# A change to a kernel

A Trainium2 kernel in raw Bass. Each change is traced through the code before it is run; then its result is given, and at the end why.

## The inputs

The reference program's inputs, by name, type and shape:

~~~text
x: float32 [8, 100, 512]
ctx_2048: float32 [8, 361, 512]
g_xattn: float32 [1]
g_ffn: float32 [1]
L0_xattn_Wq: float32 [512, 512]
L0_xattn_bq: float32 [512]
L0_xattn_Wkv: float32 [512, 1024]
L0_xattn_bkv: float32 [1024]
L0_xattn_Wp: float32 [512, 512]
L0_xattn_bp: float32 [512]
L0_ffn_Wg: float32 [16, 512]
L0_ffn_W1: float32 [16, 352, 512]
L0_ffn_W3: float32 [16, 352, 512]
L0_ffn_W2: float32 [16, 512, 352]
L0_ffn_Ws1: float32 [704, 512]
L0_ffn_Ws3: float32 [704, 512]
L0_ffn_Ws2: float32 [512, 704]
~~~

## The kernel

This version passes the check below. Parts that the changes do not touch are left out, as marked.

~~~python
import math
from contextlib import ExitStack
import concourse.bass as bass
from concourse import mybir
def gated_xattn_moe_kernel(
    nc: bass.Bass,
    x: bass.AP,
    ctx_t: bass.AP,
    g_xattn: bass.AP,
    g_ffn: bass.AP,
    wq: bass.AP,
    bq: bass.AP,
    wkv: bass.AP,
    bkv: bass.AP,
    wp: bass.AP,
    bp: bass.AP,
    wg_t: bass.AP,
    w_up: bass.AP,
    w_down: bass.AP,
    out: bass.AP,
):
    f32, bf16, i16 = mybir.dt.float32, mybir.dt.bfloat16, mybir.dt.int16
    u8, u16 = mybir.dt.uint8, mybir.dt.uint16
    ALU, ACT, AX = mybir.AluOpType, mybir.ActivationFunctionType, mybir.AxisListType
    P = 128
    NTOK, D = x.shape
    DC = D // P
    NKEY = ctx_t.shape[2]
    H, HD = 16, 32
    HG = P // HD
    NG = H // HG
    T = (NTOK + P - 1) // P
    TAIL = NTOK - (T - 1) * P
    KT = (NKEY + P - 1) // P
    KPAD = KT * P
    PAIRS = NKEY // 2
    PC = (PAIRS + P - 1) // P
    PPAD = PC * P
    VPAD = 2 * PPAD
    E = wg_t.shape[2]
    EX = w_up.shape[0]
    INTER = w_up.shape[2] // (2 * DC)
    IC = w_down.shape[2] // D
    IW = [min(P, INTER - P * c) for c in range(IC)]
    EG, TOPG, TOPK = 4, 2, 4
    SHARED = EX - E
    MAXT = (NTOK * TOPK - E) // P + E + 1
    MINT = NTOK * TOPK // P
    SU = SHARED * T
    PRE = 9
    POST = SU - PRE
    def shared_step(u):
        if u < PRE - T:
            return 0, u
        return (1, u - (PRE - T)) if u < PRE else (0, u - T)
    ADDED = [0, 4, 10, 16, 4 * T]
    POS_STEP = 3
    POS, TOT = 0, T * E
    LN_EPS = 1e-5
    QSCALE = 1.0 / math.sqrt(HD)
    LOG255 = math.log(255.0)
    BANK = 512
    NB = 3
    BLOCK_W = [PAIRS // NB + (1 if i < PAIRS % NB else 0) for i in range(NB)]
    BLOCK_A = [sum(BLOCK_W[:i]) for i in range(NB)]
    MAX_SPANS, MAX_BANK = [[(0, 0), (1, 0)], [(0, 1)], [(0, 2), (1, 1)], [(1, 2)]], [0, 2]
    EXP_SPANS, EXP_BANK = [[(0, i), (1, i)] for i in range(NB)], [3, 5]
    NM, NE, OUT_BANK = len(MAX_SPANS), len(EXP_SPANS), 7
    ctx = ExitStack()
    with ctx:
        def sb(name, shape, dt):
            return ctx.enter_context(nc.sbuf_tensor(name, shape, dt))
        def sem(name):
            return ctx.enter_context(nc.semaphore(name))
        key_parts = nc.dram_tensor("key_parts", [KPAD, H * P], bf16, kind="Internal").ap()
        expert_in = nc.dram_tensor("expert_in", [(MAXT + 1) * P, D], f32, kind="Internal").ap()
        expert_out = nc.dram_tensor("expert_out", [(MAXT + 1) * P, D], f32, kind="Internal").ap()
        ZEROED = [(expert_in, a) for a in range(MAXT + 1)]
        ZEROED += [(expert_out, a) for a in range(MINT, MAXT + 1)]
        arena_a = sb("arena_a", [P, DC * KPAD + 3 * DC * D], f32)
        arena_b = sb("arena_b", [P, 4608], f32)
        x_sb = sb("x_sb", [P, T, D], f32)
        bias_rows = sb("bias_rows", [P, 3, D], f32)
        bv_col = sb("bv_col", [P, NG], f32)
        xt = sb("xt", [P, T * D], f32)
        q_t = sb("q_t", [P, H, T * P], bf16)
        v_q = sb("v_q", [P, 2 * PC, D], bf16)
# ... lines 88 to 92 left out
        ident = sb("ident", [P, P], f32)
# ... lines 94 to 145 left out
        before = sb("before", [P, E, E], f32)
        before_g = sb("before_g", [P, EG, EG], f32)
        ps = ctx.enter_context(nc.psum_tensor("ps", [P, 8, BANK], f32))
# ... lines 149 to 151 left out
        def bf_view(a, cols):
            return arena_a[:, a:a + cols // 2].bitcast(bf16)
# ... lines 154 to 157 left out
        NK = len(k_t)
# ... lines 159 to 161 left out
        def p_room(words):
            at[0] += words
            return arena_a[:, at[0] - words:at[0]]
        p_u8 = [p_room(PPAD // 2).bitcast(u8) for _ in range(NP8)]
        pt_u8 = [p_room(PPAD // 2).bitcast(u8) for _ in range(NT8)]
        p_t = [p_room(PPAD).bitcast(bf16).rearrange("p (c q) -> p c q", q=P) for _ in range(NPT)]
        UPC, DNC = 2 * DC * INTER, IC * D
        SLOT = UPC + DNC
        RING = 3
        def slot_for(n):
            return 0 if n == 0 else 1 + (n - 1) % RING
        x_rows = xt[:, 0:2 * D].rearrange("p (b d) -> p b d", b=2)
        xe_t = xt[:, 2 * D:4 * D].rearrange("p (b k q) -> p b k q", b=2, k=DC)
        y_rows = xt[:, 4 * D:6 * D].rearrange("p (b d) -> p b d", b=2)
        xn = arena_b[:, 0:T * D].rearrange("p (t d) -> p t d", t=T)
        v_f = arena_b[:, 0:KPAD]
        v_i = arena_b[:, KPAD:KPAD + PPAD].bitcast(i16).rearrange("p (j i) -> p j i", j=2)
        v_b = arena_b[:, KPAD:KPAD + PPAD].bitcast(bf16)
        v_fs = [v_f, xt[:, 0:KPAD]]
        x_t = xt[:, :].rearrange("p (k q) -> p k q", k=DC)
        attn = xt[:, :].rearrange("p (t d) -> p t d", t=T)
        zero_tile = xt[:, KPAD:KPAD + D]
        q_f32 = q_t[:, :, :].rearrange("p h q -> p (h q)").bitcast(f32)
        attn_t = q_f32[:, 0:DC * T * P].rearrange("p (k q) -> p k q", k=DC)
        x2_t = q_f32[:, DC * T * P:2 * DC * T * P].rearrange("p (k q) -> p k q", k=DC)
        y_sb = v_q[:, :, :].rearrange("p c d -> p (c d)").bitcast(f32)[:, 0:T * D].rearrange("p (t d) -> p t d", t=T)
        wp_sb = w_qkv[:, 0, :, :]
        h_act = proj_f
        h_mul = proj_d
        h_t = proj_r
# ... lines 192 to 199 left out
        NGATHER = 8
# ... lines 201 to 203 left out
        CTX_PIECE = 6 * P
# ... lines 205 to 209 left out
        s_xn = sem("normed_ready")
# ... lines 211 to 261 left out
        s_rows = sem("token_rows_ready")
        s_slots = sem("slots_ready")
        s_zero = sem("zeros_ready")
        s_ztile = sem("zero_tile_ready")
        s_xz = sem("expert_in_zeroed")
        s_scat = [sem(f"tokens_scattered_{j}") for j in range(TOPK)]
        s_win = [sem(f"weights_in_{i}") for i in range(RING + 1)]
        s_wready = sem("expert_weights_ready")
        s_xr = [sem("expert_rows_in_0"), sem("expert_rows_in_1")]
        s_xtr = sem("expert_rows_transposes_done")
        s_xec = sem("expert_rows_transposed_copied")
        s_h = sem("up_products_done")
        s_silu = sem("silu_done")
        s_hm = sem("hidden_ready")
        s_htr = sem("hidden_transposes_done")
        s_ht = sem("hidden_transposed_copied")
        s_y = sem("down_product_done")
        s_ya = sem("down_product_read")
        s_ys = [sem("expert_rows_out_0"), sem("expert_rows_out_1")]
# ... lines 281 to 288 left out
        s_sp = sem("sp_waits_passed")
        def rows_in(s, q):
            return 16 * (s // 2 + 1) if isinstance(s, int) else (s - q) * 8 + 16
        NV = (NKEY + BANK - 1) // BANK
        LEAD = 3
        FIRST = 2
        NP = T + KT
        def spread(a, shape):
            return a.unsqueeze(2).to_broadcast(shape)
        GT = HG * (T - 1) + 1
        NTILE = NG * GT
        LAST = (NG - 1) * GT
        HEADWISE = (HG - 2) * (T - 1)
        LAST_PLACES = [(NG - 1, (NG - 1) * HG + i // (T - 1), i % (T - 1)) for i in range(HEADWISE)]
# ... lines 303 to 306 left out
        def tile_place(n):
            if n >= LAST:
                return LAST_PLACES[n - LAST]
            g, r = divmod(n, GT)
            return (g, None, T - 1) if r == GT - 1 else (g, g * HG + r // (T - 1), r % (T - 1))
        COMPLETE = [LAST + LAST_PLACES.index((NG - 1, H - 1, t)) for t in range(T - 1)]
        LAST_TAIL = LAST + LAST_PLACES.index((NG - 1, None, T - 1))
        INV_LAG = 3
        INV_ORDER = sorted([(n, t) for t, n in enumerate(COMPLETE)] + [(LAST_TAIL, None)], key=lambda a: a[0])
        block = ctx.enter_context(nc.Block())
        @block.sync
        def _(sp):
            for t in range(T):
                rows = P if t < T - 1 else TAIL
                if t == T - 1:
                    sp.wait_ge(s_pad, 1)
                sp.dma_start(x_sb[0:rows, t, :], x[t * P:t * P + rows, :]).then_inc(s_x[t], 16)
                if t == FIRST - 1:
                    sp.dma_start(w_qkv[:, 0, :, :], wq.rearrange("(k p) n -> p k n", p=P)).then_inc(s_wq, 16)
# ... lines 326 to 347 left out
            KQ = 4
            KROWS = KPAD // KQ
            def load_key_rows(head, r):
                sp.dma_start_transpose(k_t[head % NK][:, r * KROWS:(r + 1) * KROWS].unsqueeze(1),
                                       key_parts[r * KROWS:(r + 1) * KROWS, head * P:(head + 1) * P]
                                       ).then_inc(s_kt[head % NK], 16)
            def load_keys(head):
                for r in range(KQ):
                    load_key_rows(head, r)
            def transpose_values(g):
                sp.wait_ge(s_vb, g + 1)
                sp.dma_start_transpose(v_q[:, :, g * P:(g + 1) * P], v_b).then_inc(s_vq, 16)
            GROUP_AT = {NV * (g + 1) + LEAD: g for g in range(NG)}
            for kt in range(KT):
                sp.wait_ge(s_parts, kt + 1)
                if kt < 2:
                    sp.wait_ge(s_fourth, kt + 1)
                sp.dma_start(key_parts[kt * P:(kt + 1) * P, :],
                             parts[:, (T + kt) % 2].rearrange("p h g d -> p (h g d)")).then_inc(s_kp[(T + kt) % 2], 16)
                if kt == 0:
                    sp.wait_ge(s_ztile, 1)
                for rows, a in ZEROED[len(ZEROED) * kt // KT:len(ZEROED) * (kt + 1) // KT]:
                    sp.dma_start(rows[a * P:(a + 1) * P, :], zero_tile).then_inc(s_xz, 16)
                if kt in GROUP_AT and kt < KT - 1:
                    transpose_values(GROUP_AT[kt])
            sp.wait_ge(s_kp[T % 2], 16 * ((KT + 1) // 2))
            sp.wait_ge(s_kp[(T + 1) % 2], 16 * (KT // 2))
            sp.wait_ge(s_proj, NP)
            load_keys(0)
            for g in range(NG - 1):
                if NV * (g + 1) + LEAD >= KT - 1:
                    transpose_values(g)
# ... lines 380 to 382 left out
            def transpose_p(n):
                sp.wait_ge(s_exp, NE * (n + 1))
                if n >= NT8:
                    sp.wait_ge(s_conv, n - NT8 + 1)
                sp.dma_start_transpose(pt_u8[n % NT8].bitcast(u16).rearrange("p (c q) -> p c q", q=P),
                                       p_u8[n % NP8].bitcast(u16)).then_inc(s_pt[n % NT8], 16)
            for n in range(NTILE):
                g, head, t = tile_place(n)
# ... lines 391 to 404 left out
            def load_weights(n):
                slot = slot_for(n)
                sp.dma_start(arena_a[:, slot * SLOT:slot * SLOT + UPC], w_up[n]).then_inc(s_win[slot], 16)
                sp.dma_start(arena_a[:, slot * SLOT + UPC:(slot + 1) * SLOT], w_down[n]).then_inc(s_win[slot], 16)
            def weights_ready(n):
                sp.wait_ge(s_win[slot_for(n)], 32 * (1 if n == 0 else (n - 1) // RING + 1))
                sp.sem_inc(s_wready, 1)
# ... lines 412 to 419 left out
            for n in range(4, EX):
# ... lines 421 to 424 left out
                else:
                    if leaves == SHARED:
                        sp.wait_ge(s_slots, 1)
                    e = leaves - SHARED
                    sp.wait_ge(s_y, sp.value_load(end_step[0:1, e:e + 1], min_val=1, max_val=PRE + MAXT))
                    sp.sem_inc(s_sp, 1)
                load_weights(n)
            weights_ready(EX - 2)
            weights_ready(EX - 1)
            for t in range(T):
                rows = P if t < T - 1 else TAIL
                sp.wait_ge(s_store, t + 1)
                sp.dma_start(out[t * P:t * P + rows, :], y_sb[0:rows, t, :]).then_inc(s_done, 16)
            sp.wait_ge(s_done, 16 * T)
        @block.tensor
        def _(pe):
            mm = nc.tensor.matmul
            def transpose_tile(src, t, done, copied, base, bank=0):
                if t >= 2:
                    pe.wait_ge(copied, base + t - 1)
                for k in range(DC):
                    last = nc.tensor.transpose(ps[:, bank + t % 2, k * P:(k + 1) * P],
                                               src[:, t, k * P:(k + 1) * P], ident[:, :])
                last.then_inc(done, 1)
            def project(j):
                if j == 0:
# ... lines 451 to 459 left out
                for k in range(DC):
                    src = x_t[:, k, j * P:(j + 1) * P] if j < T else ctx_sb[:, k, (j - T) * P:(j - T + 1) * P]
                    last = mm(ps[:, 2 + j % 2, :], src, w_qkv[:, 0 if j < T else 1, k, :],
                              start=(k == 0), stop=(k == DC - 1))
                last.then_inc(s_proj, 1)
            pe.wait_ge(s_ident, 1)
            for t in range(T):
                pe.wait_ge(s_xn, t + 1)
                transpose_tile(xn, t, s_tr, s_xt, 0)
                if t in (1, 2):
# ... lines 470 to 472 left out
            def make_values(v):
# ... lines 474 to 481 left out
                for k in range(DC):
                    last = mm(ps[:, 4 + v % 2, 0:w], w_qkv[:, 2, k, g * P:(g + 1) * P],
                              ctx_sb[:, k, c * BANK:c * BANK + w], start=(k == 0), stop=(k == DC - 1))
                last.then_inc(s_vps, 1)
            for kt in range(KT):
                project(T + kt)
# ... lines 488 to 505 left out
            def for_max(n, j):
                if not 0 <= n < NTILE:
                    return
                g, head, t = tile_place(n)
                if t == 0 and j == 0:
                    pe.wait_ge(s_kt[head % NK], 16 * 4 * (head // NK + 1))
                c = NM * n + j
                if c >= 2:
                    pe.wait_ge(s_max, c - 1)
                products(n, MAX_SPANS[j], MAX_BANK[c % 2]).then_inc(s_qa, 1)
            def for_exp(n, j):
                if not 0 <= n < NTILE:
                    return
                c = NE * n + j
                if c >= 2:
                    pe.wait_ge(s_exp, c - 1)
                products(n, EXP_SPANS[j], EXP_BANK[c % 2]).then_inc(s_qb, 1)
            def weigh_values(n):
                if not 0 <= n < NTILE:
                    return
                g, head, t = tile_place(n)
                a, w = (g * P, P) if head is None else (head * HD, HD)
                pe.wait_ge(s_conv, n + 1)
                if n:
                    pe.wait_ge(s_ao, n)
                for c in range(2 * PC):
                    last = mm(ps[:, OUT_BANK, 0:w], p_t[n % NPT][:, c, :], v_q[:, c, a:a + w],
                              start=(c == 0), stop=(c == 2 * PC - 1))
                last.then_inc(s_av, 1)
            pe.wait_ge(s_qt[0], 16 * ((T + 1) // 2))
            pe.wait_ge(s_qt[1], 16 * (T // 2))
# ... lines 537 to 556 left out
            def turn_attention(t):
                if t < T - 1:
                    pe.wait_ge(s_attn, t + 1)
                else:
                    pe.wait_ge(s_tout, 16 * HG)
                transpose_tile(attn, t, s_otr, s_ot, 0)
            def project_out(t):
                pe.wait_ge(s_ot, t + 1)
                if t >= 2:
                    pe.wait_ge(s_x1, t - 1)
                for k in range(DC):
                    last = mm(ps[:, 2 + t % 2, :], attn_t[:, k, t * P:(t + 1) * P], wp_sb[:, k, :],
                              start=(k == 0), stop=(k == DC - 1))
                last.then_inc(s_out, 1)
            def turn_normed(t):
                pe.wait_ge(s_xn, T + t + 1)
                transpose_tile(xn, t, s_tr, s_xt, T, 5)
            def route(r):
                pe.wait_ge(s_xt, T + r + 1)
                for k in range(DC):
                    last = mm(ps[:, 4, r * E:(r + 1) * E], x2_t[:, k, r * P:(r + 1) * P], wg_sb[:, k, :],
                              start=(k == 0), stop=(k == DC - 1))
                return last
# ... lines 580 to 610 left out
            def positions():
                pe.wait_ge(s_sel, 1)
                flat = lambda a: a.rearrange("p t e -> p (t e)")
                mm(ps[:, 0, POS:POS + T * E], upper[:, :], flat(sel[:, :, :]), start=True, stop=False)
                mm(ps[:, 0, POS:POS + T * E], ones[:, :], flat(sel_before[:, :, :]), start=False, stop=True)
                mm(ps[:, 0, TOT:TOT + E], ones[:, :], sel_total[:, :], start=True, stop=True).then_inc(s_pos, 1)
            def up(src, col, q, w):
                for k in range(DC):
                    last = mm(ps[:, 1 + 2 * q + w, 0:INTER], src(k),
                              arena_a[:, bass.ds(col + (w * DC + k) * INTER, INTER)],
                              start=(k == 0), stop=(k == DC - 1))
                return last
            def transpose_hidden(u, q):
                pe.wait_ge(s_hm, u + 1)
                if not isinstance(u, int) or u >= 1:
                    pe.wait_ge(s_ht, u)
                for c in range(IC):
                    last = nc.tensor.transpose(ps[0:IW[c], 5, c * P:(c + 1) * P],
                                               h_mul[:, q, c * P:c * P + IW[c]], ident[:, :])
                last.then_inc(s_htr, 1)
            def down(u, col, q):
                pe.wait_ge(s_ht, u + 1)
                if not isinstance(u, int) or u >= 2:
                    pe.wait_ge(s_ya, u - 1)
                for c in range(IC):
                    last = mm(ps[:, 6 + q, :], h_t[0:IW[c], q, c * P:(c + 1) * P],
                              arena_a[0:IW[c], bass.ds(col + UPC + c * D, D)], start=(c == 0), stop=(c == IC - 1))
                last.then_inc(s_y, 1)
            def transpose_rows(s, q):
                pe.wait_ge(s_xr[q], rows_in(s, q))
                if not isinstance(s, int) or s >= 1:
                    pe.wait_ge(s_xec, s)
                for k in range(DC):
                    last = nc.tensor.transpose(ps[:, 0, k * P:(k + 1) * P], x_rows[:, q, k * P:(k + 1) * P],
                                               ident[:, :])
                last.then_inc(s_xtr, 1)
            def shared(u, number, t, column_of, column_before):
                q = u % 2
                src = lambda k: x2_t[:, k, t * P:(t + 1) * P]
                if u >= 2:
                    pe.wait_ge(s_hm, number - 1)
                up(src, column_of, q, 0)
                if u:
                    transpose_hidden(number - 1, 1 - q)
                up(src, column_of, q, 1).then_inc(s_h, 1)
                if u:
                    down(number - 1, column_before, 1 - q)
            for u in range(PRE):
                part, t = shared_step(u)
                if u == POS_STEP:
                    positions()
                if u in (0, PRE - T):
                    pe.wait_ge(s_wready, part + 1)
                shared(u, u, t, part * SLOT, shared_step(max(u - 1, 0))[0] * SLOT)
            transpose_rows(0, 0)
            def column(s):
                return pe.value_load(weight_col[0:1, bass.ds(s, 1)], min_val=SLOT, max_val=RING * SLOT)
            def needed(s):
                return pe.value_load(weight_need[0:1, bass.ds(s, 1)], min_val=1, max_val=EX)
            def routed(s, q, col, need, col_before, look_up):
                u = PRE + s
                src = lambda k: xe_t[:, q, k, :]
                pe.wait_ge(s_wready, need)
                pe.wait_ge(s_xec, s + 1)
                pe.wait_ge(s_hm, u - 1)
                b = (PRE + q) % 2
                up(src, col, b, 0)
                found = look_up()
                transpose_hidden(u - 1, 1 - b)
                up(src, col, b, 1).then_inc(s_h, 1)
                transpose_rows(s + 1, 1 - q)
                down(u - 1, col_before, 1 - b)
                return found
            def pair(b, first):
                s0, s1 = b * 2, b * 2 + 1
                before = shared_step(PRE - 1)[0] * SLOT if first else column(s0 - 1)
                c0, need0 = column(s0), needed(s0)
                c1, need1 = routed(s0, 0, c0, need0, before, lambda: (column(s1), needed(s1)))
                routed(s1, 1, c1, need1, c0, lambda: None)
            pe.wait_ge(s_slots, 1)
            pairs = pe.value_load(n_pairs[0:1, 0:1], min_val=(MINT + 1) // 2, max_val=MAXT // 2)
            pair(0, True)
            with pe.Fori(1, pairs) as b:
# ... lines 694 to 700 left out
        def _(act):
            chain = [0]
            def link(ins):
                chain[0] += 1
                ins.then_inc(s_act, 1)
                act.wait_ge(s_act, chain[0])
            def copy_transposed(t, done, count, copied, dst, bank=0):
                act.wait_ge(done, count + t + 1)
                src = ps[:, bank + t % 2, :].rearrange("p (k q) -> p k q", k=DC)
                nc.scalar.copy(dst[:, :, t * P:(t + 1) * P], src).then_inc(copied, 1)
            def root(n, t):
                act.wait_ge(s_var, (n - 1) * T + t + 1)
                nc.scalar.activation(std[:, t:t + 1], std[:, t:t + 1], ACT.Sqrt).then_inc(s_std, 1)
            def spread_query(j):
                act.wait_ge(s_qint, j + 1)
                if j >= 2:
                    act.wait_ge(s_qt[j % 2], 16 * (j // 2))
                nc.scalar.copy(parts[:, j % 2].rearrange("p h g d -> p g h d"),
                               proj_i[:, j % 2, :].rearrange("p (h d) -> p h d", h=H).unsqueeze(1)
                               .to_broadcast([P, HG, H, HD])).then_inc(s_qi, 1)
# ... lines 721 to 733 left out
            def copy_values(v):
                g, c = divmod(v, NV)
                w = min(BANK, NKEY - c * BANK)
                act.wait_ge(s_vps, v + 1)
                if c == 0 and g >= 2:
                    act.wait_ge(s_vi, g - 1)
                nc.scalar.activation(v_fs[g % 2][:, c * BANK:c * BANK + w], ps[:, 4 + v % 2, 0:w], ACT.Identity,
                                     bias=bv_col[:, g:g + 1]).then_inc(s_vf, 1)
            act.wait_ge(s_small, 16 * 7)
            for kt in range(KT):
                j = T + kt
                act.wait_ge(s_kd, kt + 1)
                if kt < 2:
                    act.wait_ge(s_qt[j % 2], 16 * ((T + 1 - j % 2) // 2))
                else:
                    act.wait_ge(s_kp[j % 2], 16 * (kt // 2))
                nc.scalar.copy(parts[:, j % 2, :, 0, :], proj_d[:, j % 2, :].rearrange("p (h d) -> p h d", h=H)
                               ).then_inc(s_hi, 1)
                if kt > LEAD:
                    copy_values(kt - LEAD - 1)
                act.wait_ge(s_rest, kt + 1)
                nc.scalar.copy(parts[:, j % 2, :, 1, :], proj_r[:, j % 2, :].rearrange("p (h d) -> p h d", h=H)
                               ).then_inc(s_mid, 1)
            for v in range(KT - LEAD - 1, NG * NV):
                copy_values(v)
            act.wait_ge(s_small, 16 * 7)
            nc.scalar.activation(gates[:, :], gates[:, :], ACT.Tanh).then_inc(s_gate, 1)
            def exps(n):
                g, head, t = tile_place(n)
                step_of, sums = ((tail_step[:, g:g + 1], tail_sums[:, g, :]) if head is None else
                                 (q_step[:, head, t:t + 1], exp_sums[:, head, t, :]))
                act.wait_ge(s_bias, n + 1)
                if n >= NP8:
                    act.wait_ge(s_pt[(n - NP8) % NT8], 16 * ((n - NP8) // NT8 + 1))
                for j in range(NE):
                    a, w = BLOCK_A[j], BLOCK_W[j]
                    act.wait_ge(s_qb, NE * n + j + 1)
                    bank = EXP_BANK[(NE * n + j) % 2]
                    halves = p_u8[n % NP8].rearrange("p (i j) -> p j i", j=2)
# ... lines 773 to 775 left out
            def keep_output(n):
                g, head, t = tile_place(n)
                act.wait_ge(s_av, n + 1)
                if head is not None:
                    last = nc.scalar.copy(attn[:, t, head * HD:(head + 1) * HD], ps[:, OUT_BANK, 0:HD])
                else:
                    for j in range(HG):
                        own = slice(j * HD, (j + 1) * HD)
                        last = nc.scalar.copy(attn_tail[own, g, :], ps[own, OUT_BANK, own])
                last.then_inc(s_ao, 1)
            act.wait_ge(s_buf, NP8 + 1)
            act.wait_ge(s_tail, 16 * HG)
            for n in range(NTILE):
                exps(n)
                if n == 3:
                    act.wait_ge(s_vi, NG)
                if n >= 3:
                    keep_output(n - 3)
            def copy_attention(t):
                copy_transposed(t, s_otr, 0, s_ot, attn_t)
# ... lines 796 to 803 left out
            for t in range(T + 2):
# ... lines 805 to 808 left out
                else:
                    copy_transposed(t - 2, s_tr, T, s_xt, x2_t, 5)
            act.wait_ge(s_lgc, 1)
            nc.scalar.activation(score[:, :, :], logit[:, :, :], ACT.Exp).then_inc(s_sc, 1)
            def silu(u, q):
                act.wait_ge(s_h, u + 1)
                nc.scalar.activation(h_act[:, q, 0:INTER], ps[:, 1 + 2 * q, 0:INTER], ACT.Silu).then_inc(s_silu, 1)
            def copy_hidden(u, q):
                act.wait_ge(s_htr, u + 1)
                for c in range(IC):
                    last = nc.scalar.copy(h_t[0:IW[c], q, c * P:(c + 1) * P], ps[0:IW[c], 5, c * P:(c + 1) * P])
                last.then_inc(s_ht, 1)
            def copy_rows(s, q):
                act.wait_ge(s_xtr, s + 1)
                nc.scalar.copy(xe_t[:, q, :, :], ps[:, 0, :].rearrange("p (k q) -> p k q", k=DC)).then_inc(s_xec, 1)
            act.wait_ge(s_xz, 16 * len(ZEROED))
            for u in range(PRE):
                if u:
                    copy_hidden(u - 1, (u - 1) % 2)
                silu(u, u % 2)
            copy_rows(0, 0)
            def routed(s, q):
                copy_hidden(PRE + s - 1, (PRE + q + 1) % 2)
                silu(PRE + s, (PRE + q) % 2)
                copy_rows(s + 1, 1 - q)
            act.wait_ge(s_slots, 1)
            pairs = act.value_load(n_pairs[0:1, 0:1], min_val=(MINT + 1) // 2, max_val=MAXT // 2)
            with act.Fori(0, pairs) as b:
                for q in range(2):
                    routed(b * 2 + q, q)
            for u in range(PRE, SU):
                copy_hidden(pairs * 2 + u - 1, (u - 1) % 2)
                silu(pairs * 2 + u, u % 2)
            copy_hidden(pairs * 2 + SU - 1, 1)
        @block.vector
        def _(dve):
            v = nc.vector
            chain = [0]
            def link(ins):
                chain[0] += 1
                ins.then_inc(s_dve, 1)
                dve.wait_ge(s_dve, chain[0])
            def moments(n, t):
                link(v.bn_stats(stats[:, t, :], x_sb[:, t, :]))
                link(v.bn_aggr(mean_var[:, t, :], stats[:, t, :]))
                v.tensor_scalar_add(std[:, t:t + 1], mean_var[:, t, 1:2], LN_EPS).then_inc(s_var, 1)
            def normed(n, t):
                dve.wait_ge(s_std, (n - 1) * T + t + 1)
                link(v.reciprocal(std[:, t:t + 1], std[:, t:t + 1]))
                v.tensor_scalar(xn[:, t, :], x_sb[:, t, :], mean_var[:, t, 0:1],
                                std[:, t:t + 1], ALU.subtract, ALU.mult).then_inc(s_xn, 1)
            def read_projection(j):
                pf = proj_f[:, j % 2, :]
                dve.wait_ge(s_proj, j + 1)
                if j < T:
                    v.scalar_tensor_tensor(pf, ps[:, 2 + j % 2, :], QSCALE, bias_rows[:, 0, :],
                                           ALU.mult, ALU.add).then_inc(s_pf, 1)
                else:
                    v.tensor_tensor(pf, ps[:, 2 + j % 2, :], bias_rows[:, 1, :], ALU.add).then_inc(s_pf, 1)
# ... lines 868 to 880 left out
            def bound_values(v_):
                g, c = divmod(v_, NV)
                w = min(BANK, NKEY - c * BANK)
                vals = v_fs[g % 2]
                dve.wait_ge(s_vf, v_ + 1)
                v.tensor_reduce(v_part[:, c:c + 1], vals[:, c * BANK:c * BANK + w], AX.X, ALU.max,
                                apply_absolute_value=True).then_inc(s_vmax, 1)
# ... lines 888 to 936 left out
            for i in range(NP8):
                v.memset(p_u8[i].bitcast(f32)[:, NKEY // 4:PPAD // 2], 0.0).then_inc(s_buf, 1)
            dve.wait_ge(s_xz, 16 * len(ZEROED))
            v.memset(attn[:, T - 1, :], 0.0).then_inc(s_buf, 1)
            dve.wait_ge(s_buf, NP8 + 1)
# ... lines 942 to 944 left out
            def invert(inv, sums):
                link(v.tensor_reduce(inv, sums, AX.X, ALU.add))
                v.reciprocal(inv, inv).then_inc(s_inv, 1)
            def invert_tile(t):
                dve.wait_ge(s_exp, NE * (COMPLETE[t] + 1))
                invert(inv_sum[:, :, t], exp_sums[:, :, t, :])
            def invert_tails():
                dve.wait_ge(s_exp, NE * (LAST_TAIL + 1))
                invert(tail_inv[:, :], tail_sums[:, :, :])
            def maximum(n, j):
                blocks = MAX_SPANS[j]
                w = BLOCK_W[blocks[0][1]]
                dve.wait_ge(s_qa, NM * n + j + 1)
                bank = MAX_BANK[(NM * n + j) % 2]
                v.tensor_reduce(span_max[:, n % 2, j:j + 1], ps[:, bank:bank + len(blocks), 0:w], AX.XY, ALU.max
                                ).then_inc(s_max, 1)
# ... lines 961 to 992 left out
            def residual(t):
                dve.wait_ge(s_out, t + 1)
                link(v.tensor_tensor(proj_f[:, 0, :], ps[:, 2 + t % 2, :], bias_rows[:, 2, :], ALU.add))
                v.scalar_tensor_tensor(x_sb[:, t, :], proj_f[:, 0, :], gates[:, 0:1], x_sb[:, t, :],
                                       ALU.mult, ALU.add).then_inc(s_x1, 1)
                dve.wait_ge(s_x1, t + 1)
# ... lines 999 to 1008 left out
            def compare(a, n, tmp, eq):
                shape = [P, T, n, n]
                other, own = a.unsqueeze(2).to_broadcast(shape), a.unsqueeze(3).to_broadcast(shape)
                link(v.tensor_tensor(tmp, other, own, ALU.is_gt))
                link(v.tensor_tensor(eq, other, own, ALU.is_equal))
            def ranks(dst, n, mask, tmp, eq):
                link(v.tensor_tensor(eq, eq, mask.unsqueeze(1).to_broadcast([P, T, n, n]), ALU.mult))
                link(v.tensor_tensor(tmp, tmp, eq, ALU.add))
                link(v.tensor_reduce(dst, tmp, AX.X, ALU.add))
# ... lines 1018 to 1037 left out
            def compare_experts():
                compare(logit[:, :, :], E, rank_tmp, rank_eq)
            def rank_experts():
                ranks(rank[:, :, :], E, before[:, :, :], rank_tmp, rank_eq)
            def select():
                link(v.tensor_scalar(sel[:, :, :], rank[:, :, :], TOPK - 0.5, None, ALU.is_lt))
                link(v.tensor_scalar(sel[:, T - 1, :], sel[:, T - 1, :], valid[:, 0:1], None, ALU.mult))
                link(v.memset(sel_before[:, 0, :], 0.0))
                for t in range(1, T):
                    link(v.tensor_tensor(sel_before[:, t, :], sel_before[:, t - 1, :], sel[:, t - 1, :], ALU.add))
                v.tensor_tensor(sel_total[:, :], sel_before[:, T - 1, :], sel[:, T - 1, :], ALU.add).then_inc(s_sel, 1)
            def weigh_ranks():
                for j in range(TOPK):
                    link(v.scalar_tensor_tensor(pick[:, :, :], rank[:, :, :], float(j), score[:, :, :],
                                                ALU.is_equal, ALU.mult))
                    link(v.tensor_reduce(weight_j[:, j, :], pick[:, :, :], AX.X, ALU.add))
# ... lines 1054 to 1076 left out
            def place_weights():
                shape = [P, MAXT, E]
                link(v.tensor_tensor(past[:, :, :], end_tile[:, :].unsqueeze(1).to_broadcast(shape),
                                     tile_no[:, :].unsqueeze(2).to_broadcast(shape), ALU.is_le))
                link(v.tensor_reduce(tile_expert[:, :], past[:, :, :], AX.X, ALU.add))
                link(v.tensor_scalar(tile_expert[:, :], tile_expert[:, :], float(E - 1), None, ALU.min))
                link(v.tensor_scalar(weight_need[:, :], tile_expert[:, :], float(SHARED + 1), None, ALU.add))
                link(v.tensor_scalar(weight_col[:, :], tile_expert[:, :], 1.0 / RING, None, ALU.mult))
                link(v.tensor_scalar(tile_tmp[:, :], weight_col[:, :], -float(RING), float(SHARED), ALU.mult, ALU.add))
                link(v.tensor_tensor(tile_tmp[:, :], tile_tmp[:, :], tile_expert[:, :], ALU.add))
                v.tensor_scalar(weight_col[:, :], tile_tmp[:, :], float(SLOT), None, ALU.mult).then_inc(s_slots, 1)
            def gate(u, q):
                dve.wait_ge(s_silu, u + 1)
                if not isinstance(u, int) or u >= 2:
                    dve.wait_ge(s_htr, u - 1)
                v.tensor_tensor(h_mul[:, q, 0:INTER], ps[:, 2 + 2 * q, 0:INTER], h_act[:, q, 0:INTER],
                                ALU.mult).then_inc(s_hm, 1)
            def keep_shared(u, number):
                part, t = shared_step(u)
                dve.wait_ge(s_y, number + 1)
                if u < PRE and (part == 0 or t >= PRE - T):
                    v.tensor_copy(y_sb[:, t, :], ps[:, 6 + u % 2, :]).then_inc(s_ya, 1)
                else:
                    dve.wait_ge(s_ya, number)
                    v.tensor_tensor(y_sb[:, t, :], ps[:, 6 + u % 2, :], y_sb[:, t, :], ALU.add).then_inc(s_ya, 1)
            def keep_routed(s, q, stored):
                dve.wait_ge(s_y, PRE + s + 1)
                if stored is not None:
                    dve.wait_ge(s_ys[q], stored)
                v.tensor_copy(y_rows[:, q, :], ps[:, 6 + (PRE + q) % 2, :]).then_inc(s_ya, 1)
# ... lines 1107 to 1127 left out
            def keep_pair(b, first):
                gate(PRE + b * 2, PRE % 2)
                keep_routed(b * 2 - 1, 1, None if first else (b - 1) * 16)
                gate(PRE + b * 2 + 1, (PRE + 1) % 2)
                keep_routed(b * 2, 0, b * 16)
# ... lines 1133 to 1135 left out
            def add_gathered(n):
                t, j = divmod(n, TOPK)
                rows = P if t < T - 1 else TAIL
                dve.wait_ge(s_gat[n % NGATHER], 16 * (n // NGATHER + 1))
                if j:
                    dve.wait_ge(s_comb, n)
                v.scalar_tensor_tensor(y_sb[0:rows, t, :], gathered[0:rows, n % NGATHER, :],
                                       weight_j[0:rows, j, t:t + 1], y_sb[0:rows, t, :],
                                       ALU.mult, ALU.add).then_inc(s_comb, 1)
            def finish(t, kept):
                rows = P if t < T - 1 else TAIL
                dve.wait_ge(s_comb, (t + 1) * TOPK)
                dve.wait_ge(s_ya, kept)
                v.scalar_tensor_tensor(y_sb[0:rows, t, :], y_sb[0:rows, t, :], gates[0:rows, 1:2],
                                       x_sb[0:rows, t, :], ALU.mult, ALU.add).then_inc(s_store, 1)
            added, finished = 0, 0
            for k in range(POST):
# ... lines 1153 to 1160 left out
                if added < ADDED[k]:
                    dve.wait_ge(s_ya, pairs * 2 + u)
                while added < ADDED[k]:
                    add_gathered(added)
# ... lines 1165 to 1173 left out
        def _(pool):
            p = nc.gpsimd
            p.memset(x_sb[:, T - 1, :], 0.0).then_inc(s_pad, 1)
            p.memset(ctx_sb[:, :, NKEY:KPAD], 0.0).then_inc(s_pool, 1)
            p.memset(ident[:, :], 0.0).then_inc(s_pool, 1)
            pool.wait_ge(s_pool, 2)
            p.affine_select(out=ident[:, :], in_=ident[:, :], compare_op=ALU.not_equal, fill=1.0, base=0,
# ... lines 1181 to 1193 left out
            p.affine_select(out=valid[:, :], in_=ones[:, 0:1], compare_op=ALU.is_gt, fill=0.0, base=TAIL,
                            pattern=[[0, 1]], channel_multiplier=-1).then_inc(s_zero, 1)
            p.iota(iota_i[:, :], [[1, MAXT]], base=0, channel_multiplier=0).then_inc(s_zero, 1)
            pool.wait_ge(s_zero, 2)
            p.tensor_copy(tile_no[:, :], iota_i[:, :]).then_inc(s_zero, 1)
# ... lines 1199 to 1205 left out
            pool.wait_ge(s_proj, T)
            p.memset(zero_tile, 0.0).then_inc(s_ztile, 1)
            for kt in range(KT):
                j = T + kt
# ... lines 1210 to 1221 left out
            def normalise(i, done, t):
                pool.wait_ge(s_inv, i + 1)
                pool.wait_ge(s_ao, done + 1)
                inv = tail_inv[:, :] if t is None else inv_sum[:, :, t]
                p.tensor_scalar(inv, inv, 1e-8, None, ALU.max).then_inc(s_low, 1)
                pool.wait_ge(s_low, i + 1)
                if t is None:
                    p.tensor_tensor(attn_tail, attn_tail, spread(inv, [P, NG, HD]), ALU.mult).then_inc(s_tnorm, 1)
                else:
                    a = attn[:, t, :].rearrange("p (h d) -> p h d", h=H)
                    p.tensor_tensor(a, a, spread(inv, [P, H, HD]), ALU.mult).then_inc(s_attn, 1)
# ... lines 1233 to 1238 left out
                for i, (done, t) in enumerate(INV_ORDER):
                    if n == min(done + 3, max(done, NTILE - 2)):
                        normalise(i, done, t)
                if n == 12:
                    pool.wait_ge(s_wp, 16)
                    pool.wait_ge(s_vi, NG)
                if 12 <= n < 12 + DC:
                    p.tensor_scalar(wp_sb[:, n - 12, :], wp_sb[:, n - 12, :], v_step[:, n - 12:n - 11], None,
                                    ALU.mult).then_inc(s_wps, 1)
            pool.wait_ge(s_rows, 1)
            pool.wait_ge(s_xz, 16 * len(ZEROED))
            for n in range(T * TOPK):
                t, j = divmod(n, TOPK)
                rows = P if t < T - 1 else TAIL
                p.indirect_dma_start(out=expert_in, out_offset=bass.IndirectOffsetOnAxis(ap=slot_i[0:rows, j, t:t + 1], axis=0),
                                     in_=xn[0:rows, t, :], in_offset=None).then_inc(s_scat[j], 16)
            for j in range(TOPK):
                pool.wait_ge(s_scat[j], 16 * T)
            def load_rows(s, q):
                pool.dma_start(x_rows[:, q, :], expert_in[bass.ds(s * P, P), :]).then_inc(s_xr[q], 16)
            def store_rows(s, q):
                pool.wait_ge(s_ya, PRE + s + 1)
                pool.dma_start(expert_out[bass.ds(s * P, P), :], y_rows[:, q, :]).then_inc(s_ys[q], 16)
            load_rows(0, 0)
            load_rows(1, 1)
            pool.wait_ge(s_slots, 1)
            pairs = pool.value_load(n_pairs[0:1, 0:1], min_val=(MINT + 1) // 2, max_val=MAXT // 2)
            def move_pair(b, first):
                for q in range(2):
                    pool.wait_ge(s_xtr, b * 2 + q + 1)
                    load_rows(b * 2 + q + 2, q)
                    if not first:
                        store_rows(b * 2 + q - 2, q)
            move_pair(0, True)
            with pool.Fori(1, pairs) as b:
                move_pair(b, False)
            for q in range(2):
                store_rows(pairs * 2 - 2 + q, q)
            for q in range(2):
                pool.wait_ge(s_ys[q], pairs * 16)
                pool.sem_inc(s_all_out, 1)
            for n in range(T * TOPK):
# ... lines 1281 to 1287 left out
def kernel(**inputs):
# ... lines 1289 to 1292 left out
    P = 128
    a = {k: _np.asarray(v) for k, v in inputs.items()}
    x, ctx = a["x"], a["ctx_2048"]
    D = x.shape[-1]
    DC = D // P
    w1, w3, w2 = a["L0_ffn_W1"], a["L0_ffn_W3"], a["L0_ffn_W2"]
    E, I = w1.shape[:2]
# ... lines 1300 to 1302 left out
    IC = (I + P - 1) // P
    def up(w):
        return w.reshape(-1, I, DC, P).transpose(0, 3, 2, 1)
    def down(w):
        full = _np.zeros((w.shape[0], IC * P, D), w.dtype)
        full[:, :I] = w.transpose(0, 2, 1)
        return full.reshape(-1, IC, P, D).transpose(0, 2, 1, 3)
# ... lines 1310 to 1328 left out
    args = [nc.dram_tensor(f"in_{k}", v.shape, _mybir.dt.from_np(v.dtype), kind="ExternalInput").ap()
            for k, v in laid.items()]
    args.append(nc.dram_tensor("out_0", laid["x"].shape, _mybir.dt.float32, kind="ExternalOutput").ap())
# ... lines 1332 to 1335 left out
~~~

## The check

Each version is built for the chip and then run in the instruction-level simulator with its race detector on. The run must end, and the outputs must be finite and agree with the reference within bounds. A version can fail by a data race, a semaphore race, a deadlock, NaN or inf, wrong values, a read of memory that it has not written, or a refusal by the build. The simulator fills memory that was never written with NaN and refuses most reads of bytes that still belong to an earlier tile. The race detector takes semaphore waits and drains, with what follows from them, as order. Queue order serves between TensorE's matmuls and transposes, except in the row-tile case below; on another engine it does not order a compute instruction's write after an earlier compute instruction's read, whatever the distance. It also counts as data races, when nothing orders them, two engines on one PSUM bank and 32-partition quadrant, reads included; two matmuls from different row tiles of one tiling mode into one bank and quadrant; and two Pool instructions in which different Q7 cores both read or both write the same 16 partitions, the cores being counted from each operand's start partition. A wait on an engine's compute instruction covers its earlier compute instructions. Most reads of SBUF or PSUM bytes last written under another tensor's name are refused, padding included.

## Change 1, to the kernel above

~~~diff
--- before.py
+++ after.py
@@ -73,7 +73,7 @@
         def sem(name):
             return ctx.enter_context(nc.semaphore(name))
         key_parts = nc.dram_tensor("key_parts", [KPAD, H * P], bf16, kind="Internal").ap()
-        expert_in = nc.dram_tensor("expert_in", [(MAXT + 1) * P, D], f32, kind="Internal").ap()
+        expert_in = nc.dram_tensor("expert_in", [(MAXT + 1) * P, 2 * D], u16, kind="Internal").ap()
         expert_out = nc.dram_tensor("expert_out", [(MAXT + 1) * P, D], f32, kind="Internal").ap()
         ZEROED = [(expert_in, a) for a in range(MAXT + 1)]
         ZEROED += [(expert_out, a) for a in range(MINT, MAXT + 1)]
@@ -170,7 +170,8 @@
         RING = 3
         def slot_for(n):
             return 0 if n == 0 else 1 + (n - 1) % RING
-        x_rows = xt[:, 0:2 * D].rearrange("p (b d) -> p b d", b=2)
+        x_rows = xt[:, 0:2 * D].bitcast(u16).rearrange("p (b c) -> p b c", b=2)
+        x_turned = [a.bitcast(u16).rearrange("p (r q) -> p r q", q=P) for a in (xt[:, 6 * D:7 * D], arena_b[:, 8 * D:9 * D])]
         xe_t = xt[:, 2 * D:4 * D].rearrange("p (b k q) -> p b k q", b=2, k=DC)
         y_rows = xt[:, 4 * D:6 * D].rearrange("p (b d) -> p b d", b=2)
         xn = arena_b[:, 0:T * D].rearrange("p (t d) -> p t d", t=T)
@@ -179,6 +180,7 @@
         v_b = arena_b[:, KPAD:KPAD + PPAD].bitcast(bf16)
         v_fs = [v_f, xt[:, 0:KPAD]]
         x_t = xt[:, :].rearrange("p (k q) -> p k q", k=DC)
+        xn_halves = xt[:, :].bitcast(u16).rearrange("p (t h d) -> p t h d", t=T, h=2)
         attn = xt[:, :].rearrange("p (t d) -> p t d", t=T)
         zero_tile = xt[:, KPAD:KPAD + D]
         q_f32 = q_t[:, :, :].rearrange("p h q -> p (h q)").bitcast(f32)
@@ -268,7 +270,8 @@
         s_win = [sem(f"weights_in_{i}") for i in range(RING + 1)]
         s_wready = sem("expert_weights_ready")
         s_xr = [sem("expert_rows_in_0"), sem("expert_rows_in_1")]
-        s_xtr = sem("expert_rows_transposes_done")
+        s_half = sem("normed_halves_parted")
+        s_turn = sem("expert_rows_turned")
         s_xec = sem("expert_rows_transposed_copied")
         s_h = sem("up_products_done")
         s_silu = sem("silu_done")
@@ -367,7 +370,8 @@
                 if kt == 0:
                     sp.wait_ge(s_ztile, 1)
                 for rows, a in ZEROED[len(ZEROED) * kt // KT:len(ZEROED) * (kt + 1) // KT]:
-                    sp.dma_start(rows[a * P:(a + 1) * P, :], zero_tile).then_inc(s_xz, 16)
+                    sp.dma_start(rows[a * P:(a + 1) * P, :],
+                                 zero_tile.bitcast(u16) if rows is expert_in else zero_tile).then_inc(s_xz, 16)
                 if kt in GROUP_AT and kt < KT - 1:
                     transpose_values(GROUP_AT[kt])
             sp.wait_ge(s_kp[T % 2], 16 * ((KT + 1) // 2))
@@ -636,14 +640,6 @@
                     last = mm(ps[:, 6 + q, :], h_t[0:IW[c], q, c * P:(c + 1) * P],
                               arena_a[0:IW[c], bass.ds(col + UPC + c * D, D)], start=(c == 0), stop=(c == IC - 1))
                 last.then_inc(s_y, 1)
-            def transpose_rows(s, q):
-                pe.wait_ge(s_xr[q], rows_in(s, q))
-                if not isinstance(s, int) or s >= 1:
-                    pe.wait_ge(s_xec, s)
-                for k in range(DC):
-                    last = nc.tensor.transpose(ps[:, 0, k * P:(k + 1) * P], x_rows[:, q, k * P:(k + 1) * P],
-                                               ident[:, :])
-                last.then_inc(s_xtr, 1)
             def shared(u, number, t, column_of, column_before):
                 q = u % 2
                 src = lambda k: x2_t[:, k, t * P:(t + 1) * P]
@@ -662,7 +658,6 @@
                 if u in (0, PRE - T):
                     pe.wait_ge(s_wready, part + 1)
                 shared(u, u, t, part * SLOT, shared_step(max(u - 1, 0))[0] * SLOT)
-            transpose_rows(0, 0)
             def column(s):
                 return pe.value_load(weight_col[0:1, bass.ds(s, 1)], min_val=SLOT, max_val=RING * SLOT)
             def needed(s):
@@ -678,7 +673,6 @@
                 found = look_up()
                 transpose_hidden(u - 1, 1 - b)
                 up(src, col, b, 1).then_inc(s_h, 1)
-                transpose_rows(s + 1, 1 - q)
                 down(u - 1, col_before, 1 - b)
                 return found
             def pair(b, first):
@@ -818,19 +812,29 @@
                 for c in range(IC):
                     last = nc.scalar.copy(h_t[0:IW[c], q, c * P:(c + 1) * P], ps[0:IW[c], 5, c * P:(c + 1) * P])
                 last.then_inc(s_ht, 1)
-            def copy_rows(s, q):
-                act.wait_ge(s_xtr, s + 1)
-                nc.scalar.copy(xe_t[:, q, :, :], ps[:, 0, :].rearrange("p (k q) -> p k q", k=DC)).then_inc(s_xec, 1)
+            def turn_rows(s, q):
+                act.dma_start_transpose(x_turned[q], x_rows[:, q, :]).then_inc(s_turn, 16)
+            def join_halves(s, q):
+                act.wait_ge(s_turn, (s + 1) * 16)
+                nc.scalar.copy(xe_t[:, q, :, :].rearrange("p k q -> p (k q)").bitcast(u16)
+                               .rearrange("p (r h) -> p r h", h=2),
+                               x_turned[q].rearrange("p (h k) q -> p (k q) h", h=2)).then_inc(s_xec, 1)
             act.wait_ge(s_xz, 16 * len(ZEROED))
             for u in range(PRE):
                 if u:
                     copy_hidden(u - 1, (u - 1) % 2)
                 silu(u, u % 2)
-            copy_rows(0, 0)
+            for q in range(2):
+                act.wait_ge(s_xr[q], rows_in(q, q))
+                turn_rows(q, q)
+            join_halves(0, 0)
             def routed(s, q):
+                act.wait_ge(s_xec, s + 1)
+                act.wait_ge(s_xr[q], rows_in(s + 2, q))
                 copy_hidden(PRE + s - 1, (PRE + q + 1) % 2)
+                turn_rows(s + 2, q)
                 silu(PRE + s, (PRE + q) % 2)
-                copy_rows(s + 1, 1 - q)
+                join_halves(s + 1, 1 - q)
             act.wait_ge(s_slots, 1)
             pairs = act.value_load(n_pairs[0:1, 0:1], min_val=(MINT + 1) // 2, max_val=MAXT // 2)
             with act.Fori(0, pairs) as b:
@@ -839,6 +843,7 @@
             for u in range(PRE, SU):
                 copy_hidden(pairs * 2 + u - 1, (u - 1) % 2)
                 silu(pairs * 2 + u, u % 2)
+            act.wait_ge(s_turn, pairs * 32 + 32)
             copy_hidden(pairs * 2 + SU - 1, 1)
         @block.vector
         def _(dve):
@@ -1245,13 +1250,19 @@
                 if 12 <= n < 12 + DC:
                     p.tensor_scalar(wp_sb[:, n - 12, :], wp_sb[:, n - 12, :], v_step[:, n - 12:n - 11], None,
                                     ALU.mult).then_inc(s_wps, 1)
+            for t in range(T):
+                pool.wait_ge(s_xn, T + t + 1)
+                p.tensor_copy(xn_halves[:, t, :, :],
+                              xn[:, t, :].bitcast(u16).rearrange("p (d h) -> p h d", h=2)).then_inc(s_half, 1)
+            pool.wait_ge(s_half, T)
             pool.wait_ge(s_rows, 1)
             pool.wait_ge(s_xz, 16 * len(ZEROED))
             for n in range(T * TOPK):
                 t, j = divmod(n, TOPK)
                 rows = P if t < T - 1 else TAIL
                 p.indirect_dma_start(out=expert_in, out_offset=bass.IndirectOffsetOnAxis(ap=slot_i[0:rows, j, t:t + 1], axis=0),
-                                     in_=xn[0:rows, t, :], in_offset=None).then_inc(s_scat[j], 16)
+                                     in_=xn_halves[0:rows, t, :, :].rearrange("p h d -> p (h d)"),
+                                     in_offset=None).then_inc(s_scat[j], 16)
             for j in range(TOPK):
                 pool.wait_ge(s_scat[j], 16 * T)
             def load_rows(s, q):
@@ -1265,7 +1276,7 @@
             pairs = pool.value_load(n_pairs[0:1, 0:1], min_val=(MINT + 1) // 2, max_val=MAXT // 2)
             def move_pair(b, first):
                 for q in range(2):
-                    pool.wait_ge(s_xtr, b * 2 + q + 1)
+                    pool.wait_ge(s_turn, (b * 2 + q + 1) * 16)
                     load_rows(b * 2 + q + 2, q)
                     if not first:
                         store_rows(b * 2 + q - 2, q)
~~~

### Trace

1. Hunks in order.
 - `expert_in` becomes `[(MAXT + 1) * P, 2 * D]` u16; row bytes are unchanged.
 - `x_rows` becomes a u16 view of `xt[:, 0:2 * D]`. `x_turned` is new, on `xt[:, 6D:7D]` and `arena_b[:, 8D:9D]`. `xn_halves` is a u16 view over all of `xt`.
 - `s_xtr` goes; `s_half` and one `s_turn` arrive.
 - SP zeroes `expert_in` through a u16 view of `zero_tile`.
 - PE loses `transpose_rows`, its bank 0 writes and its waits on `s_xr` and `s_xec`.
 - ACT loses `copy_rows` and gains `turn_rows` (DMA transpose), `join_halves` and a final wait.
 - Pool gains T copies that part the halves, scatters from `xn_halves`, and paces loads by `s_turn`.

2. Sizes. `ADDED` ends in `4 * T` with 28 tiles times ranks if T = 7. `PRE = 9`, two shared parts and five `ADDED` entries agree: SU = 14, POST = 5. With D = 512, `xt` has 3584 words, so 6D:7D is its last tile. `arena_b` has 4608 words = 9D, so 8D:9D ends exactly at the edge. `x_rows` (0:2D), `xe_t` (2D:4D), `y_rows` (4D:6D) and `x_turned[0]` (6D:7D) are disjoint. `xn` ends at 7D in `arena_b`, below `x_turned[1]`. The tensor names are unchanged underneath, since all are views. Where `gathered` lies is left out.

3. Does parting the halves overwrite `attn` while it is needed? `xn_halves[:, t]` covers f32 columns tD:(t+1)D, which is `attn[:, t, :]`. Pool waits `s_xn >= T + t + 1`. That follows `residual(t)` and its `s_out` wait; `project_out(t)` waits `s_ot`, which follows the PE transpose of that attention tile. The last reader is therefore finished. For t = 0, 3 and 6 the same chain holds. The copy is u16 to u16, SBUF to SBUF, and 16-bit integers are exact through fp32. Input words index d then h, output h then d, so low halves occupy columns 0:512 and high halves 512:1024.

4. Do the scatters see finished halves? `pool.wait_ge(s_half, T)` comes first; T increments by Pool reach 7 only when all copies have completed. The DMA source and destination are both u16, so no cast arises. `load_rows` overwrites `x_rows`, once part of the scatter source, only after `pool.wait_ge(s_scat[j], 16 * T)` for every j. The zero fill precedes by `s_xz`, and its source is a u16 view of the same number of bytes as the destination.

5. Is the transpose legal and its layout right? It is issued from ACT, writes SBUF, has a 2-byte dtype and 128 partitions: the Trainium skill's DMA page lists these conditions for the crossbar transpose. Input `[128, 1024]` gives output `[128, 8, 128]` with block r = h*4 + k. `"p (h k) q -> p (k q) h"` yields 512 pairs, low half then high half. The destination, `xe_t` as u16 `"p (r h) -> p r h"`, has the same 512 by 2 shape and restores each f32. Layout closes.

6. Do SP transposes overlap ACT transposes? ACT reaches `turn_rows` after `s_xr`, which is after routing and hence after attention. The SP transposes fed that attention, with `weigh_values` waiting `s_conv` and the value transposes consumed before it. Two streams are not in flight together.

7. Can the buffers be overwritten early? `routed(s, q)` waits `s_xec >= s + 1` before `turn_rows(s + 2, q)`, so the join of step s has read `x_turned[q]`. `join_halves(s + 1, 1 - q)` writes the `xe_t` half last read by PE in step s - 1. The preceding `silu(PRE + s)` waits `s_h`, whose increment is on a later matmul; that closes it. At s = 0 the other half of `xe_t` has no reader yet.

8. Load counts: `rows_in(0, 0)` = 16 and `rows_in(1, 1)` = 16. For s = 2b + q, `rows_in(s + 2, q)` = (2b + 2)*8 + 16 = 16b + 32: 32 at b = 0, and two loads exist on `s_xr[q]` by then. At b = 5 it is 112, seven loads. At b = pairs - 1 the load number is 2*pairs - 1 + q, plus one, which `move_pair(pairs - 1)` issues. Consistent.

9. Can the new ACT wait deadlock? ACT at s = 2b + 1 needs load 2b + 3. Pool first runs `store_rows(2b - 2, 0)`, needing `s_ya >= PRE + 2b - 1`. The down product for 2b - 2 is issued in PE's routed step 2b - 1, served by ACT's `copy_hidden` in step 2b - 1. That is earlier than step 2b + 1. Pool's load also needs transpose 2b + 1, already issued by ACT in step 2b - 1. No cycle appears.

10. Who can satisfy `s_turn` waits? The preamble is:
 `for q in range(2):` / `act.wait_ge(s_xr[q], rows_in(q, q))` / `turn_rows(q, q)`, then `join_halves(0, 0)`.
 Both transposes do `.then_inc(s_turn, 16)`. Between them stands only a wait on `s_xr[1]`. Load 1 was issued directly after load 0, with no dependence on transpose 0. Transposes 0 and 1 can therefore be in flight together. `join_halves(0, 0)` then executes `act.wait_ge(s_turn, 16)`. The semaphore will receive 32, and either DMA's increments can contribute to the first 16.

11. Does the issuing queue order them? The Trainium skill's DMA page says completion is not FIFO per issuing engine. It adds that two in-flight DMAs sharing one semaphore can meet a wait before the earlier one has landed. Queue order does not close the question.

12. Does the loop restore order? At s = 0, `s_xec >= 1` covers join 0 only, and `s_xr[0] >= 32` needs Pool past `s_turn >= 16`, the same ambiguous threshold. `turn_rows(2, 0)` follows, then `join_halves(1, 1)` waits 32. Transpose 1 may still be unfinished, and transpose 2 can add to the count. In a middle step s = 10, transposes 11 and 12 may overlap while the wait is for 12*16 = 192. At the end, `s_turn >= pairs * 32 + 32` counts every transpose and is unambiguous, but it is too late.

13. Pool has the same fault: `pool.wait_ge(s_turn, (b * 2 + q + 1) * 16)` at b = 0, q = 0 waits 16 and then reloads `x_rows[:, 0, :]`, still possibly being read by transpose 0. The partial waits on `s_pt[n % NT8]`, `s_kp[... % 2]` and `s_xr[q]` have separate semaphores by slot. A data race on `x_turned[0]` or `x_rows[0]` is a consequence of this same threshold.

14. Weighing. Views, layout, load counts, bank use and progress close on printed lines. The remaining fault is that `s_turn >= 16` can be met by increments of two unordered DMAs, first at `join_halves(0, 0)` and at Pool's first `move_pair` wait. It exists in the program on every run, ahead of any loop trip. The forecast is a semaphore race report; a data race on the same bytes is the next possibility.

Verdict before the run: it fails with a semaphore race (chance of passing: 12 in 100).

### Result

The version failed with a semaphore race.

~~~text
SemaphoreRace: Pool (I-11232) waits for semaphore $197 expert_rows_turned >= 16, which can be met by Activation (I-8066) (incremented it to 16) and also by Activation (I-8068) (incremented it to 32): on hardware the wait may pass after either.
~~~

## Trying a fix

Steps 10 and 13 already found this. Pool I-11232 is the first `move_pair` wait, `s_turn >= 16` on semaphore $197. Activation I-8066 and I-8068 are preamble transposes 0 and 1, raising it to 16 and 32. Each buffer needs its own semaphore and count.

~~~diff
--- before.py
+++ after.py
@@ -272,5 +272,5 @@
         s_xr = [sem("expert_rows_in_0"), sem("expert_rows_in_1")]
         s_half = sem("normed_halves_parted")
-        s_turn = sem("expert_rows_turned")
+        s_turn = [sem("expert_rows_turned_0"), sem("expert_rows_turned_1")]
         s_xec = sem("expert_rows_transposed_copied")
         s_h = sem("up_products_done")
@@ -814,7 +814,7 @@
                 last.then_inc(s_ht, 1)
             def turn_rows(s, q):
-                act.dma_start_transpose(x_turned[q], x_rows[:, q, :]).then_inc(s_turn, 16)
+                act.dma_start_transpose(x_turned[q], x_rows[:, q, :]).then_inc(s_turn[q], 16)
             def join_halves(s, q):
-                act.wait_ge(s_turn, (s + 1) * 16)
+                act.wait_ge(s_turn[q], rows_in(s, q))
                 nc.scalar.copy(xe_t[:, q, :, :].rearrange("p k q -> p (k q)").bitcast(u16)
                                .rearrange("p (r h) -> p r h", h=2),
@@ -844,5 +844,6 @@
                 copy_hidden(pairs * 2 + u - 1, (u - 1) % 2)
                 silu(pairs * 2 + u, u % 2)
-            act.wait_ge(s_turn, pairs * 32 + 32)
+            for q in range(2):
+                act.wait_ge(s_turn[q], pairs * 16 + 16)
             copy_hidden(pairs * 2 + SU - 1, 1)
         @block.vector
@@ -1277,5 +1278,5 @@
             def move_pair(b, first):
                 for q in range(2):
-                    pool.wait_ge(s_turn, (b * 2 + q + 1) * 16)
+                    pool.wait_ge(s_turn[q], b * 16 + 16)
                     load_rows(b * 2 + q + 2, q)
                     if not first:
~~~

On each semaphore, transpose s + 2 is issued only after join s has passed its wait and after Pool has passed the wait that precedes load s + 2. Both waits then have one meaning. The counts `rows_in(s, q)`, `b * 16 + 16` and the final `pairs * 16 + 16` match pairs + 1 transposes per buffer. One more semaphore is needed, and unprinted users of `xt` or `arena_b` could still hide a data race; success is likely. Chance of passing: 80 in 100.

The patched version passed the check.

The pass confirms the cause: with one semaphore per buffer, each Pool and ACT wait has one meaning. It also bears out the counts and the extra semaphore, and under this check the feared clashes in `xt` and `arena_b` did not appear. The patch cures the fault and adds no needless order, since transposes 0 and 1 can still be in flight together. It gives up no part of the change. The final waits were not tested alone, and the patched version was not run on a chip.

## Why change 1 failed

The deciding rule is on the Trainium skill's DMA page: completion is not FIFO per issuing engine, and two DMAs in flight on one semaphore can fill each other's count. On a chip, Pool could therefore overwrite rows still being read, or the join could take stale bytes (not run). Before the change `s_xtr` counted TensorE transposes, which complete in program order.

The trace in hindsight. Steps 10 and 11 decided it, and step 13 named the very Pool wait that was reported. Step 1 is too broad if its "its" is read as PE's: only the bank 0 writes and the waits inside `transpose_rows` go, while PE still waits for `s_xec` in `routed` and writes bank 0 in `positions()`. The forecast does not rest on it. The early reload of `x_rows[:, 0, :]` in step 13 has the same cause and is absent from the patched version. The pass supports the closing of layout and progress under the check. Steps 3 and 6 rest partly on left-out lines, the second-pass normalisation and the value waits; a simulator pass does not settle them for a chip.

To carry over. When engine work counted on one semaphore is turned into DMAs, check whether two of them can be in flight at any wait below the full total. One issuing queue does not order their completions, so at such a wait each in-flight slot needs its own count, unless the wait can ask for the total of all the DMAs in flight.
